# Two mixture-of-experts feed-forward layers with pooling and adaptive layer normalization

A Trainium2 kernel in Tile, and a series of changes to it. Each change is traced through the code, then its result is given.

The kernel pools the tokens of eight batches, runs a first expert layer over five units of token tiles, adapts and normalizes each unit, and scatters every token's two routed rows to the DRAM tensor `xs`. `listed` puts the 128-row expert tiles in slots, and a software pipeline runs `fetch`, `turn`, `hidden` and `output` on each slot, with matmuls on TensorE, activations on ScalarE and elementwise work on VectorE. Outputs below `PLACED` are scattered to `ys`; later ones are summed in PSUM through one-hot `homes` matrices. Finished batches are loaded back from `ys`, added to `resid` and stored. Tile derives the semaphores from recorded accesses, except where `declare_no_dep` removes an edge, and the tail runs in program order under `manual_schedule`.

## The inputs

The reference program's inputs, by name, type and shape:

~~~text
x: float32 [8, 256, 128]
itok_B_0_2: int32 [8]
itok_B_0_8: int32 [8]
L0_cond_W1: float32 [128, 32]
L0_cond_b1: float32 [32]
L0_cond_v: float32 [32]
L0_ffn_gate_weight: float32 [8, 128]
L0_ffn_w1: float32 [8, 512, 128]
L0_ffn_b1: float32 [8, 512]
L0_ffn_w2: float32 [8, 128, 512]
L0_ffn_b2: float32 [8, 128]
L1_cond_W1: float32 [10, 128, 32]
L1_cond_b1: float32 [10, 32]
L1_cond_W2: float32 [10, 32, 128]
L1_cond_b2: float32 [10, 128]
L1_cond_gamma: float32 [10, 128]
L1_cond_beta: float32 [10, 128]
L1_ffn_gate_w: float32 [128, 8]
L1_ffn_w1: float32 [8, 128, 512]
L1_ffn_b1: float32 [8, 512]
L1_ffn_w2: float32 [8, 512, 128]
L1_ffn_b2: float32 [8, 128]
L1_ffn_gamma: float32 [128]
L1_ffn_beta: float32 [128]
~~~

## The kernel

This version passes the check below. Parts that the changes do not touch are left out, as marked.

~~~python
import itertools
from collections import deque
from contextlib import ExitStack
import concourse.bass as bass
import concourse.tile as tile
from concourse import mybir
from concourse.masks import make_identity
from concourse._compat import with_exitstack
F32 = mybir.dt.float32
I32 = mybir.dt.int32
BF16 = mybir.dt.bfloat16
AF = mybir.ActivationFunctionType
ALU = mybir.AluOpType
AX = mybir.AxisListType
SYNC = mybir.DependencyInfo(mybir.DependencyClass.Sync, mybir.DependencyReason.DATA)
SP, PE, DVE = mybir.EngineType.SP, mybir.EngineType.PE, mybir.EngineType.DVE
ACT, POOL = mybir.EngineType.Activation, mybir.EngineType.Pool
PSUM = bass.MemoryType.PSUM
DRAM = bass.MemoryType.DRAM
B, S, D = 8, 256, 128
P = 128
NT = B * S // P
NG = 4
GT = NT // NG
GN = GT * P
UNITS = [(0, 0, 4), (1, 0, 4), (2, 0, 4), (3, 0, 2), (3, 2, 2)]
NU = len(UNITS)
SLOTS = {2: 17, 3: 21, 4: 39}
E, HC = 8, 4
A = 32
LANE = 64
NL = 10
KTH = 4 * 128 * 6 - 1
NEG = -1.0e30
LN_EPS = 1.0e-5
NSCR = 15
RCAP = NT * P
ROWS = E * RCAP
ROW_BITS = 15
RW = D + 2
NSLOT = SLOTS[NU - 1]
SURE = 36
EARLY = 6
FIRST = 4
CLASSES = 3
SETTLED = max(SLOTS[NU - 2] + E, 4 * EARLY + E - 1)
SETTLED_FIRST = max(SLOTS[NU - 2] + E, 4 * FIRST + E - 1)
PLACED = SURE - 4
LATE = B - EARLY
assert PLACED >= SETTLED and LATE * 2 == GT
NOWHERE = 1 << 20
SEARCH = 16
SEARCH_GAP = 3
CHAIN_GAP = 5
GATES_GAP = 16
DRAIN = 4
LEAD = 5
FORWARD = 3
PRIMED = 3
AHEAD = 2
TOGETHER = 4
# ... lines 62 to 68 left out
C_LG = C_B21 + E
C_LB = C_LG + 1
NCOL = C_LB + 1
XW = D + E + 1
def halves(u):
    g, o, nt = UNITS[u]
    b = (g * GT + o) // 2
    return (b, b + 1) if nt == GT else (b, b)
@with_exitstack
def tile_adaln_ffn_d2(ctx: ExitStack, tc: tile.TileContext, x, ptype, lang, cols, b1v,
# ... lines 79 to 81 left out
    const = ctx.enter_context(tc.tile_pool(name="const", bufs=1))
    first = ctx.enter_context(tc.tile_pool(name="first", bufs=E))
    keep = ctx.enter_context(tc.tile_pool(name="keep", bufs=NG))
    work = ctx.enter_context(tc.tile_pool(name="work", bufs=2))
    small = ctx.enter_context(tc.tile_pool(name="small", bufs=4))
    dram = ctx.enter_context(tc.tile_pool(name="dram", bufs=1, space=DRAM))
    psb = ctx.enter_context(tc.tile_pool(name="psb", bufs=4, space=PSUM))
    psy = ctx.enter_context(tc.tile_pool(name="psy", bufs=2, space=PSUM))
    pss = ctx.enter_context(tc.tile_pool(name="pss", bufs=2, space=PSUM))
    xg, xp = [], []
    for g in range(NG):
        xg.append(keep.tile([P, GT, XW], F32, tag="xg", name=f"xg{g}"))
        xp.append(work.tile([P, 2, S], F32, tag="scr", name=f"xp{g}", bufs=NSCR))
    ptb = const.tile([P, B], I32, name="ptb")
    lgi = const.tile([P, B], I32, name="lgi")
    col = const.tile([P, NCOL], F32, name="col")
    bva = const.tile([A, 2], F32, name="bva")
    ident = const.tile([P, P], F32, name="ident")
    beginning = ExitStack()
    beginning.enter_context(tc.manual_schedule(engines={PE, DVE, ACT, POOL}))
    ones = const.tile([P, P], F32, name="ones")
    nc.vector.memset(ones, 1.0)
    make_identity(nc, ident)
    used = const.tile([P, E], F32, name="used")
# ... lines 106 to 108 left out
    for g in range(NG - 1):
        for i, queue in enumerate((nc.sync, nc.scalar)):
            queue.dma_start(out=xp[g][:, i, :], in_=xv[g, i].rearrange("p u d -> p (u d)"))
    nc.sync.dma_start(out=bva, in_=b1v)
    nc.scalar.dma_start(out=xp[NG - 1], in_=xv[NG - 1].rearrange("b p u d -> p b (u d)"))
    nc.sync.dma_start(out=lgi, in_=lang.partition_broadcast(P))
    for g in range(NG):
        for i in range(2):
            nc.sync.dma_start(out=xg[g][:, 2 * i:2 * i + 2, :D], in_=xv[g, i])
    w10s, w20s = [], []
    for e in range(E):
        t = first.tile([P, HC * P], F32, tag="w1", name=f"w10_{e}")
        nc.sync.dma_start(out=t, in_=w10[e])
        w10s.append(t)
        t = first.tile([P, HC, D], F32, tag="w2", name=f"w20_{e}")
        nc.sync.dma_start(out=t, in_=w20[e])
        w20s.append(t)
    for g in range(NG):
        nc.gpsimd.memset(xg[g][:, :, XW - 1:], 1.0)
    of_tile = const.tile([P, 2, 2], F32, name="of_tile")
# ... lines 129 to 132 left out
    hide = work.tile([P, HC, GN], F32, tag="hT", name="hide")[:, :3, :]
# ... lines 134 to 138 left out
    at_home = const.tile([P, B], F32, name="at_home")
# ... lines 140 to 142 left out
    jrow = const.tile([P, 2], F32, name="jrow")
    nc.gpsimd.iota(jrow, pattern=[[1, 2]], base=0, channel_multiplier=2,
                   allow_small_or_imprecise_dtypes=True)
    ptf = const.tile([P, B], F32, name="ptf")
    nc.gpsimd.tensor_copy(ptf, ptb)
    e0 = const.tile([P, B], F32, name="e0")
    nc.gpsimd.tensor_scalar(e0, ptf, 0.0, None, ALU.is_equal)
    e1 = const.tile([P, B], F32, name="e1")
    nc.gpsimd.tensor_scalar(e1, ptf, 1.0, None, ALU.is_equal)
    kind = const.tile([P, B], I32, name="kind")
# ... lines 153 to 158 left out
    for u, (g, o, nt) in enumerate(UNITS):
        la = const.tile([LANE + A + 1, D + 1], F32, name=f"lw2_{u}")
        las.append(la)
        for i, b in enumerate(halves(u)):
            if nt == GT or not i:
                t = const.tile([P, A], F32, name=f"lw1_{b}")
# ... lines 165 to 167 left out
            if nt == GT or not i:
                t = const.tile([P, 2 * D], F32, name=f"lgb_{b}")
                nc.sync.dma_start(out=t, in_=lgb[bass.ds(langs[b], 1), :].rearrange("o w -> (o w)").partition_broadcast(P))
                lgs.append(t)
    logit = const.tile([P, E, NT], F32, name="logit")
    xT, poolT, resid, gd0 = {}, {}, {}, {}
    done = set()
    def scratch(name):
        return work.tile([P, 2, S], F32, tag="scr", name=name, bufs=NSCR)
    front = work.tile([P, HC, GN], F32, tag="hT", name="front").rearrange("p c n -> p (c n)")
# ... lines 178 to 180 left out
    idle = pss.tile([P, GN], F32, tag="sm", name="idle")
    def pass_time(n, weights, rhs):
        for _ in range(n):
            nc.tensor.matmul(idle[:, :rhs.shape[1]], lhsT=weights, rhs=rhs, start=True, stop=True)
    pass_time(6, ones, ones)
    vw = small.tile([P, 2, A], F32, tag="sl", name="vw", bufs=1)
    nc.vector.memset(vw, 0.0)
    bv = const.tile([P, 2], F32, name="bv")
    def turned_tokens(g):
        tp = psb.tile([P, GT, P], F32, tag="big", name=f"xTp{g}")
        for t in range(GT):
            nc.tensor.transpose(tp[:, t, :], xp[g][:, t // 2, t % 2 * P:(t % 2 + 1) * P], ident)
        xT[g] = keep.tile([P, GN], F32, tag="xT", name=f"xT{g}")
        (nc.scalar.copy if g < NG - 1 else nc.vector.tensor_copy)(xT[g], tp.rearrange("p t d -> p (t d)"))
    units, inner, gps = {}, {}, {}
    def products(g):
        units[g] = psb.tile([P, P], F32, tag="big", name=f"units{g}")
        for t in range(GT):
            nc.tensor.matmul(units[g][t * A:(t + 1) * A, :], lhsT=col[:, C_W1:C_W1 + A],
                             rhs=xT[g][:, t * P:(t + 1) * P], start=True, stop=True)
    def bent(g):
        inner[g] = const.tile([P, P], F32, name=f"inner{g}")
        nc.scalar.activation(inner[g], units[g], AF.Tanh, bias=bv[:, 0:1])
    gates_at, gates_of = {}, {}
    def gate_logits(g):
        gates_at[g] = psb.tile([P, P], F32, tag="big", name=f"g0p{g}")
        for t in range(GT):
            nc.tensor.matmul(gates_at[g][t * A:(t + 1) * A, :], lhsT=col[:, C_G0:C_G0 + A],
                             rhs=xT[g][:, t * P:(t + 1) * P], start=True, stop=True)
    def gates_down(g):
        gates_of[g] = work.tile([P, P], F32, tag="gT", name=f"g0s{g}")
        nc.scalar.copy(gates_of[g], gates_at[g])
    def gates_turned(g, space):
        gates_at[g] = space[0].tile([P, GT, A], F32, tag=space[1], name=f"g0t{g}")
        nc.tensor.transpose(gates_at[g].rearrange("p t c -> p (t c)"), gates_of[g], ident)
    def taken(g):
        nc.scalar.copy(xg[g][:, :, D:D + E], gates_at[g][:, :, :E])
    sp = pss.tile([P, S], F32, tag="sm", name="scp")
    def scores(groups):
        for u in range(2):
            for g in groups:
                nc.tensor.matmul(sp[g * A:(g + 1) * A, :].rearrange("b (p u) -> b p u", u=2)[:, :, u],
                                 lhsT=vw[:, u, :], rhs=inner[g], start=True, stop=True)
# ... lines 224 to 227 left out
    bvp = psy.tile([P, 2], F32, tag="y", name="bvp")
# ... lines 229 to 245 left out
    out8 = const.tile([P, 3], F32, name="out8")
    for i, flag in enumerate((e0, e1)):
        own = small.tile([P, B], F32, tag="own", name=f"own{i}", bufs=2)
# ... lines 249 to 252 left out
    cnt = const.tile([P, 2, B], F32, name="cnt")
    def places(jt):
        c1 = small.tile([P, 2], F32, tag="c1", name=f"c1_{jt}")
        nc.vector.tensor_scalar(c1[:, 0:1], jrow[:, jt:jt + 1], float(2 - S), None, ALU.add)
        nc.vector.tensor_scalar(c1[:, 1:2], jrow[:, jt:jt + 1], -1.0, 1.0, ALU.mult, ALU.add)
        nc.vector.tensor_scalar(cnt[:, jt, :], e0, c1[:, 0:1], float(S - 1), ALU.mult, ALU.add)
        nc.vector.scalar_tensor_tensor(cnt[:, jt, :], e1, c1[:, 1:2], cnt[:, jt, :], ALU.mult, ALU.add)
    def table(b):
        return nc.values_load(kind[0:1, b:b + 1], engines=(DVE,), min_val=0, max_val=2,
                              skip_runtime_bounds_check_because="2 - 2 e0 - e1, of flags")
    tables = {0: table(0)}
    places(0)
    slp = psy.tile([P, NG, 2, 2], F32, tag="y", name="slp")
# ... lines 266 to 268 left out
    sl = const.tile([P, NG, 2, 2], F32, name="sl")
# ... lines 270 to 284 left out
    tops = [psb.tile([P, S], F32, tag="big", name="top0"), pss.tile([P, S], F32, tag="sm", name="top1")]
    idle = pss.tile([P, GN], F32, tag="sm", name="idle2")
    for g in range(1, NG):
        pair = psb.tile([P, 2, S], F32, tag="big", name=f"tops{g}")
# ... lines 289 to 298 left out
    def probs(b):
        g, i = b // 2, b % 2
        m = scratch(f"probs{b}")
        at = tables.pop(b) if b in tables else table(b)
        nc.vector.tensor_tensor(m, hide[:, bass.ds(at, 1), :].rearrange("p k (t j) -> p (k t) j", t=2),
                                tops[b].unsqueeze(1).to_broadcast([P, 2, S]), ALU.subtract)
        for lt in range(2):
            nc.scalar.activation(m[:, lt, :], m[:, lt, :], AF.Exp, bias=sl[:, g, lt, i:i + 1])
        masks[b] = m
    pooled = {}
    def pool(b, space):
        m, g, i = masks[b], b // 2, b % 2
        pp = space[0].tile([P, 2, XW], F32, tag=space[1], name=f"poolp{b}")
        for jt in range(2):
            for lt in range(2):
                nc.tensor.matmul(pp[:, jt, :], lhsT=m[:, lt, jt * P:(jt + 1) * P], rhs=xg[g][:, 2 * i + lt, :],
                                 start=(lt == 0), stop=(lt == 1))
        pooled[b] = pp
    def scaled(b):
        pp = pooled[b]
        rs = small.tile([P, 2], F32, tag="rs", name=f"rs{b}")
        nc.vector.tensor_tensor(rs, pp[:, :, XW - 1], cnt[:, :, b], ALU.mult)
        nc.vector.reciprocal(rs, rs)
        pooled[b] = scratch(f"pooled{b}")[:, :, :D]
        nc.vector.tensor_tensor(pooled[b], pp[:, :, :D], rs.unsqueeze(2).to_broadcast([P, 2, D]), ALU.mult)
        nc.vector.tensor_tensor(logit.rearrange("p e t -> p t e")[:, 2 * b:2 * b + 2, :], pp[:, :, D:D + E],
                                rs.unsqueeze(2).to_broadcast([P, 2, E]), ALU.mult)
    def turned(g, space):
        tp = space[0].tile([P, GT, P], F32, tag=space[1], name=f"poolTp{g}")
        for t in range(GT):
            nc.tensor.transpose(tp[:, t, :], pooled[2 * g + t // 2][:, t % 2, :], ident)
        poolT[g] = keep.tile([P, GN], F32, tag="poolT", name=f"poolT{g}")
        nc.vector.tensor_copy(poolT[g], tp.rearrange("p t d -> p (t d)"))
        done.add(("pool", g))
# ... lines 333 to 336 left out
    BIG, Y, SM = (psb, "big"), (psy, "y"), (pss, "sm")
# ... lines 338 to 349 left out
    def poolings():
        pool(7, SM)
        for b in (2, 3, 7):
            scaled(b)
        yield
        yield
        for g in range(1, NG):
            turned(g, SM)
            yield
            yield
    nhalf = const.tile([P, GT], F32, name="nhalf")
    begin = nc.gpsimd.memset(nhalf, -0.5)
    tc.add_manual_dep(begin.ins, apart.ins.name, SYNC, reason="leaves the vector engine its port until then")
    rank = const.tile([P, E], F32, name="rank")
    nc.gpsimd.iota(rank, pattern=[[-1, E]], base=E, channel_multiplier=0,
                   allow_small_or_imprecise_dtypes=True)
    tri = const.tile([P, P], BF16, name="tri")
# ... lines 367 to 369 left out
    one16 = const.tile([P, P], BF16, name="one16")
    nc.gpsimd.memset(one16, 1.0)
    eoff = const.tile([P, E], F32, name="eoff")
    nc.gpsimd.iota(eoff, pattern=[[RCAP, E]], base=0, channel_multiplier=0,
                   allow_small_or_imprecise_dtypes=True)
    dest = const.tile([P, 2, NT], I32, name="dest")
    nc.gpsimd.iota(dest.rearrange("p s (n t) -> p s n t", t=2), pattern=[[1, 2], [4 * P, B], [2, 2]], base=0,
                   channel_multiplier=4)
    full = const.tile([P, NT], F32, name="full")
    nc.gpsimd.iota(full, pattern=[[P, NT]], base=P, channel_multiplier=0,
                   allow_small_or_imprecise_dtypes=True)
    begun = const.tile([P, NT], F32, name="begun")
    nc.gpsimd.iota(begun, pattern=[[P, NT]], base=1, channel_multiplier=0,
                   allow_small_or_imprecise_dtypes=True)
    upto = const.tile([P, E, E], F32, name="upto")
# ... lines 385 to 387 left out
    kth = const.tile([P, NSLOT], F32, name="kth")
    nc.gpsimd.iota(kth, pattern=[[1, NSLOT]], base=0, channel_multiplier=0,
                   allow_small_or_imprecise_dtypes=True)
    empty = work.tile([P, GT, RW], F32, tag="zr", name="empty", bufs=4)
    nc.gpsimd.memset(empty, 0.0)
    steps = const.tile([P, SEARCH + 1, 3], I32, name="steps")
# ... lines 394 to 403 left out
    nowhere = const.tile([P, GT], F32, name="nowhere")
    nc.gpsimd.memset(nowhere, float(NOWHERE))
    has = [const.tile([LANE + A + 1, S], F32, name=f"ha{i}") for i in range(2)]
# ... lines 407 to 410 left out
    b2p = pss.tile([E, P], F32, tag="sm", name="b2p")
    nc.tensor.transpose(b2p, col[:, C_B21:C_B21 + E], ident)
    b2r = const.tile([E, P], F32, name="b2r")
    nc.vector.tensor_copy(b2r, b2p)
    def rows_to_dram(src, n, name):
        tp = pss.tile([P, P], F32, tag="sm", name=f"gTp_{name}")
        nc.tensor.transpose(tp[:n, :], src, ident)
        ts = work.tile([P, P], F32, tag="gT", name=f"gT_{name}")
        nc.vector.tensor_copy(ts[:n, :], tp[:n, :])
        d = dram.tile([n, P], F32, name=f"gd_{name}")
        nc.gpsimd.dma_start(out=d, in_=ts[:n, :])
        return d
    def threshold():
        lflat = logit.rearrange("p e t -> p (e t)")
        def below(values, name):
            n = values.shape[1]
            c = small.tile([P, 3], BF16, tag="kc", name=f"kc_{name}")
            for i in range(n):
                flags = small.tile([P, P], BF16, tag="flags", name=f"fl_{name}_{i}", bufs=2)
                with nc.allow_low_precision("counts up to 128, which bf16 holds exactly"):
                    nc.vector.tensor_scalar(flags, lflat, values[:, i:i + 1], None, ALU.is_lt, ALU.add,
                                            accum_out=c[:, i:i + 1])
            tot = pss.tile([P, 3], F32, tag="sm", name=f"kt_{name}")
            nc.tensor.matmul(tot[:, :n], lhsT=one16, rhs=c[:, :n], start=True, stop=True)
            return tot[:, :n]
        tot = below(steps.bitcast(F32)[:, SEARCH, 0:1], "s")
        found = small.tile([P, 1], I32, tag="found", name="found_s")
        nc.vector.tensor_scalar(found, tot, float(KTH), -1.0, ALU.is_gt, ALU.mult)
        for k, low in enumerate((*range(29, 0, -2), 0)):
            n = 3 if low else 1
            trial = small.tile([P, 3], I32, tag="tr", name=f"tr_{low}")[:, :n]
# ... lines 442 to 445 left out
            ok = small.tile([P, 3], F32, tag="ok", name=f"ok_{low}")[:, :n]
            up = small.tile([P, 1], F32, tag="up", name=f"up_{low}")
            nc.vector.tensor_scalar(ok, tot, float(KTH), None, ALU.is_le, ALU.add, accum_out=up)
            bits = small.tile([P, 1], I32, tag="bits", name=f"bits_{low}")
            nc.vector.tensor_scalar(bits, up, float(1 << low), None, ALU.mult)
            after = small.tile([P, 1], I32, tag="found", name=f"found_{low}")
            nc.vector.tensor_tensor(after, found, bits, ALU.bitwise_xor)
            found = after
        gate = const.tile([P, P], F32, name="gate")
# ... lines 455 to 458 left out
    def tokens_first(src, nt, name):
        tp = pss.tile([P, GT, P], F32, tag="sm", name=name)
        for t in range(nt):
            nc.tensor.transpose(tp[:, t, :], src[:, t * P:(t + 1) * P], ident)
        return tp[:, :nt, :]
    def normed(src, dst, name, wait=0):
        nt = src.shape[1]
        mv = small.tile([P, GT, 2], F32, tag="mv", name=f"mv_{name}")
        for t in range(nt):
            st = small.tile([P, 6], F32, tag="st", name=f"st_{name}_{t}")
# ... lines 469 to 472 left out
        ve = small.tile([P, GT], F32, tag="ve", name=f"ve_{name}")[:, :nt]
        nc.vector.tensor_scalar(ve, mv[:, :nt, 1], LN_EPS, None, ALU.add)
        rstd = small.tile([P, GT], F32, tag="rstd", name=f"rstd_{name}")[:, :nt]
# ... lines 476 to 486 left out
    def over_experts(v):
        return v.unsqueeze(2).to_broadcast([P, v.shape[1], E])
    def top_one(v, name):
        nt = v.shape[1]
        mx = small.tile([P, GT], F32, tag="mx", name=f"mx_{name}")[:, :nt]
        nc.vector.tensor_reduce(mx, v, AX.X, ALU.max)
        s = small.tile([P, GT, E], F32, tag="s", name=f"s_{name}")[:, :nt, :]
        nc.vector.tensor_tensor(s, v, over_experts(mx), ALU.is_equal)
        nc.vector.tensor_tensor(s, s, rank.unsqueeze(1).to_broadcast([P, nt, E]), ALU.mult)
        ms = small.tile([P, GT], F32, tag="ms", name=f"ms_{name}")[:, :nt]
        nc.vector.tensor_reduce(ms, s, AX.X, ALU.max)
        oh = small.tile([P, GT, E], F32, tag="oh", name=f"oh_{name}")[:, :nt, :]
        nc.vector.tensor_tensor(oh, s, over_experts(ms), ALU.is_equal)
        return oh, mx
    xs = dram.tile([ROWS + GT * P, RW], F32, name="xs")
    ys = dram.tile([2 * NT * P, D], F32, name="ys")
    last, lists, scatters, tiles = [None], {}, [], []
    holding = const.tile([P, CLASSES - 1, E], F32, name="holding")
    b2d = dram.tile([E, P], F32, name="b2d")
    b2all = const.tile([P, E, D], F32, name="b2all")
    w21 = const.tile([P, E, HC * D], F32, name="w21")
# ... lines 508 to 517 left out
    def cumulated(f, name):
        shape = [P, CLASSES, E, E]
        c3 = small.tile(shape, F32, tag="c3", name=f"c3_{name}", bufs=1)
        nc.vector.tensor_tensor(c3, upto.unsqueeze(1).to_broadcast(shape), f.unsqueeze(2).to_broadcast(shape), ALU.mult)
        cf = small.tile([P, CLASSES, E], F32, tag="cf", name=f"cf_{name}", bufs=2)
        nc.vector.tensor_reduce(cf, c3, AX.X, ALU.add)
        for i in range(1, CLASSES):
            nc.vector.tensor_scalar(cf[:, i, :], cf[:, i, :], cf[:, i - 1, E - 1:], None, ALU.add)
        return cf
    def tiles_of(counts, edges, name, f=None):
        c2 = small.tile([P, E, NT], F32, tag="c2", name=f"c2_{name}", bufs=1)
        nc.vector.tensor_tensor(c2, counts.unsqueeze(2).to_broadcast([P, E, NT]),
                                edges.unsqueeze(1).to_broadcast([P, E, NT]), ALU.is_ge)
        if f is None:
            f = small.tile([P, E], F32, tag="f", name=f"nf_{name}", bufs=2)
        nc.vector.tensor_reduce(f, c2, AX.X, ALU.add)
        return f
    def listed(f, cf, first, k0, k1, name, skip=0):
        n, ne, counted = k1 - k0, CLASSES * E, kth[:, skip:skip + k1 - k0]
        shape = [P, n, ne]
        past = small.tile(shape, F32, tag="past", name=f"past_{name}", bufs=1)
        nc.vector.tensor_tensor(past, counted.unsqueeze(2).to_broadcast(shape),
                                cf.rearrange("p i e -> p (i e)").unsqueeze(1).to_broadcast(shape), ALU.is_ge)
        ek = small.tile([P, n], F32, tag="ek", name=f"ek_{name}", bufs=1)
# ... lines 542 to 544 left out
        step = small.tile([P, ne], F32, tag="step", name=f"step_{name}", bufs=1)
# ... lines 546 to 550 left out
        row = small.tile([P, n], F32, tag="row", name=f"row_{name}", bufs=1)
# ... lines 552 to 558 left out
        rows = const.tile([P, 2, n], I32, name=f"rows_{name}")
# ... lines 560 to 562 left out
    def adapt(u, acc):
# ... lines 564 to 566 left out
        x2T = work.tile([P, GN], F32, tag="x2T", name=f"x2T{u}")[:, :n]
# ... lines 568 to 570 left out
        x2 = work.tile([P, GT, D], F32, tag="x2", name=f"x2_{u}")[:, :nt, :]
# ... lines 572 to 574 left out
        hp = psb.tile([LANE + A, S], F32, tag="big", name=f"adp{u}")[:, :m]
# ... lines 576 to 582 left out
        dps = [psb.tile([P, 2, D], F32, tag="big", name=f"dp{u}_{i}") for i in range(2)]
# ... lines 584 to 588 left out
        z = work.tile([P, GT, D], F32, tag="xr", name=f"xr{u}")[:, :nt, :]
        for i in range(2):
            part = slice(i * nt // 2, (i + 1) * nt // 2)
            nc.vector.tensor_tensor(z[:, part, :], dps[i][:, :nt // 2, :], x2[:, part, :], ALU.add)
        yield
        last_unit = u == NU - 1
        yield from normed(z, z, f"l{u}", int(last_unit))
        if not last_unit:
            yield
        for i, b in enumerate(batches):
# ... lines 599 to 602 left out
        zr = [work.tile([P, GT, RW], F32, tag="zr", name=f"zr{u}_{s}", bufs=4)[:, :nt, :] for s in range(2)]
        zn = zr[0][:, :, :D]
        yield from normed(z, zn, f"f{u}", 3 * last_unit)
        if nt == GT:
            resid[g] = keep.tile([P, GT, D], F32, tag="xT", name=f"resid{g}")
        elif not o:
            resid[g] = const.tile([P, GT, D], F32, name=f"resid{g}")
        r = resid[g][:, o:o + nt, :]
        nc.gpsimd.tensor_tensor(r, x2, z, ALU.add)
        if not last_unit:
            nc.scalar.copy(zr[1][:, :, :D], zn)
        for s in range(2):
            nc.gpsimd.tensor_copy(zr[s].bitcast(I32)[:, :, D], dest[:, s, t0:t0 + nt])
        for _ in range(CHAIN_GAP if nt == GT else not last_unit):
            yield
        zp = psb.tile([P, GT, P], F32, tag="big", name=f"znp{u}")[:, :nt, :]
        for t in range(nt):
            nc.tensor.transpose(zp[:, t, :], zn[:, t, :], ident)
        if nt == GT:
            zt = keep.tile([P, GN], F32, tag="poolT", name=f"znT{u}")
        else:
            zt = work.tile([P, n], F32, tag="znT", name=f"znT{u}", bufs=1)
        nc.vector.tensor_scalar(zt, zp.rearrange("p t d -> p (t d)"), col[:, C_LG:C_LG + 1],
                                col[:, C_LB:C_LB + 1], ALU.mult, ALU.add)
        yield
        if not last_unit:
            yield
        if nt == GT:
            lq = pss.tile([P, P], F32, tag="sm", name=f"l1q{u}")
            for t in range(nt):
                nc.tensor.matmul(lq[t * A:(t + 1) * A, :], lhsT=col[:, C_G1:C_G1 + A], rhs=zt[:, t * P:(t + 1) * P],
                                 start=True, stop=True)
            ls = work.tile([P, P], F32, tag="gT", name=f"l1s{u}")
            nc.vector.tensor_copy(ls, lq)
            yield
            yield
            lp = pss.tile([P, GT, A], F32, tag="sm", name=f"l1p{u}")
            nc.tensor.transpose(lp.rearrange("p t c -> p (t c)"), ls, ident)
            lp = lp[:, :, :E]
        else:
            lp = pss.tile([P, GT, E], F32, tag="sm", name=f"l1p{u}")[:, :nt, :]
            for t in range(nt):
                nc.tensor.matmul(lp[:, t, :], lhsT=zt[:, t * P:(t + 1) * P], rhs=col[:, C_G1:C_G1 + E],
                                 start=True, stop=True)
        lg = small.tile([P, GT, E], F32, tag="ex", name=f"lg{u}")[:, :nt, :]
        nc.vector.tensor_copy(lg, lp)
        oh1, l1 = top_one(lg, f"p{u}")
        yield
        rest = small.tile([P, GT, E], F32, tag="ex2", name=f"rest{u}")[:, :nt, :]
# ... lines 652 to 654 left out
        th = small.tile([P, GT], F32, tag="den", name=f"th{u}")[:, :nt]
# ... lines 656 to 659 left out
        sel = small.tile([P, GT, E], BF16, tag="sel", name=f"sel{u}")[:, :nt, :]
        nc.vector.tensor_tensor(sel, oh1, oh2, ALU.add)
        sofar = small.tile([P, GT + 1, E], BF16, tag="sofar", name=f"sofar{u}", bufs=2)[:, :nt + 1, :]
# ... lines 663 to 671 left out
        kp = pss.tile([P, GT + 1, E], F32, tag="sm", name=f"kp{u}")[:, :nt + 1, :]
        flat = kp.rearrange("p t e -> p (t e)")
        nc.tensor.matmul(flat, lhsT=one16, rhs=sofar.rearrange("p t e -> p (t e)"), start=True, stop=False)
        nc.tensor.matmul(flat[:, :nt * E], lhsT=tri, rhs=sel.rearrange("p t e -> p (t e)"), start=False, stop=True)
        for s in range(2):
            nc.vector.tensor_scalar(zr[s][:, :, D + 1], th, 0.5 - s, 0.5, ALU.mult, ALU.add)
        yield
        at = small.tile([P, GT, E], F32, tag="at", name=f"at_{u}")[:, :nt, :]
        nc.vector.tensor_tensor(at, kp[:, :nt, :], eoff.unsqueeze(1).to_broadcast([P, nt, E]), ALU.add)
        if u in SLOTS:
            counts = small.tile([P, E], F32, tag="counts", name=f"counts{u}", bufs=2)
            nc.vector.tensor_copy(counts, kp[:, nt, :])
        for i, n0 in enumerate((FIRST, EARLY)):
            if t0 + nt == 2 * n0:
                some = small.tile([P, E], F32, tag="some", name=f"some{i}", bufs=1)
                nc.vector.tensor_copy(some, kp[:, nt, :])
                tiles_of(some, begun, f"some{i}", holding[:, i, :])
        for s, oh in enumerate((oh1, oh2)):
            wh = small.tile([P, GT, E], F32, tag="s", name=f"wh{u}_{s}")[:, :nt, :]
            nc.vector.tensor_tensor(wh, oh, at, ALU.mult)
            pos = small.tile([P, GT], I32, tag="pos", name=f"pos{u}_{s}")[:, :nt]
            with nc.allow_low_precision("whole numbers below 2 ** 24"):
                nc.vector.tensor_reduce(pos, wh, AX.X, ALU.add)
            for t in range(nt):
# ... lines 696 to 699 left out
                tc.add_to_no_dep_group("scattered", move.ins)
                scatters.append((u, move.ins.name))
                tc.add_to_no_dep_group(f"scattered {u}", move.ins)
                for v in range(u):
                    if v in SLOTS:
                        tc.declare_no_dep(move.ins, group=f"loads {v}", reason="full tiles get no more rows")
            yield
        if u in SLOTS:
            k0, k1 = SLOTS.get(u - 1, 0), SLOTS[u]
            f = tiles_of(counts, begun if u == NU - 1 else full, str(u))
            at2, f2, new = (small.tile([P, CLASSES, E], F32, tag=t, name=f"{t}{u}", bufs=1) for t in ("at2", "f2", "new"))
# ... lines 711 to 716 left out
            cf = cumulated(f2, str(u))
            lists[u] = listed(f2, cf, at2, k0, min(k1, SURE), str(u))
            if u == NU - 1:
                total = const.tile([P, 1], I32, name="total")
                nc.vector.tensor_copy(total, cf[:, CLASSES - 1, E - 1:])
                tiles.append(total)
                lists[NU] = listed(f2, cf, at2, SURE, k1, "rest", SURE - k0)
            if u < NU - 1:
                nc.vector.tensor_tensor(new, cf, f2, ALU.subtract)
# ... lines 726 to 732 left out
    def run(key, steps):
        yield from steps
        done.add(key)
    ready = itertools.count(-GATES_GAP)
    gates0 = []
    def pump():
        if gd0:
            n = next(ready)
            if not n:
                gates0.append(gd0[0])
            if waiting and n >= 0 and n % DRAIN == 0:
                waiting.popleft()()
        if behind:
            if next(behind[0], done) is done:
                behind.popleft()
    def finished(key):
        while key not in done:
            pump()
    def layer(name, act, sources, w1s, w2s, cb1, cb2, gates, before, then, early):
        accs, missing = {}, [E] * NU
        def accumulate(u, e, y, bias):
            g, o, nt = UNITS[u]
            n, t0 = nt * P, e * NT + g * GT + o
            gbc = work.tile([P, GN], F32, tag="gbc", name=f"gbc_{name}{u}_{e}", bufs=4)[:, :n]
            nc.sync.dma_start(out=gbc, in_=gates[0][t0:t0 + nt, :].rearrange("t p -> (t p)").partition_broadcast(P))
            begun = u in accs
            if not begun:
                accs[u] = work.tile([P, GN], F32, tag="acc", name=f"acc_{name}{u}", bufs=3)[:, :n]
            part = work.tile([P, GN], F32, tag="part", name=f"part_{name}{u}_{e}")[:, :n] if begun else accs[u]
            if bias is None:
                nc.vector.tensor_tensor(part, y, gbc, ALU.mult)
            else:
                nc.vector.scalar_tensor_tensor(part, y, bias, gbc, ALU.add, ALU.mult)
            if begun:
                nc.vector.tensor_tensor(accs[u], accs[u], part, ALU.add)
            missing[u] -= 1
            if not missing[u]:
                behind.append(run((name, u), then(u, accs[u])))
        def second(u, e, hT):
            nt = UNITS[u][2]
            n = nt * P
            yp = psy.tile([P, GN], F32, tag="y", name=f"yp_{name}{u}_{e}")[:, :n]
# ... lines 775 to 781 left out
            else:
                y = scratch(f"y_{name}{u}_{e}").rearrange("p a b -> p (a b)")[:, :n]
                nc.scalar.activation(y, yp, AF.Identity, bias=b2)
                waiting.append(lambda u=u, e=e, y=y: accumulate(u, e, y, None))
        due = deque()
        for u, (g, o, nt) in enumerate(UNITS):
            n = nt * P
            finished((before, g))
            for e in range(E):
                hT = work.tile([P, HC, GN], F32, tag="hT", name=f"hT_{name}{u}_{e}")[:, :, :n]
                for c in range(HC):
                    hp = psb.tile([P, GN], F32, tag="big", name=f"hp_{name}{u}_{e}_{c}")[:, :n]
# ... lines 794 to 799 left out
                if due:
                    second(*due.popleft())
                due.append((u, e, hT))
        early()
        second(*due.popleft())
    def listing(k):
        return min(u for u in SLOTS if k < SLOTS[u])
    def slot(k):
        u = listing(k)
        return (lists[NU], k - SURE) if k >= SURE else (lists[u], k - SLOTS.get(u - 1, 0))
    def expert(k, *engines):
        rows, i = slot(k)
        return nc.values_load(rows[0:1, 1, i:i + 1], engines=engines, min_val=0, max_val=E - 1,
                              skip_runtime_bounds_check_because="at most E - 1, a sum of flags")
    weights = {}
    def first_products(k):
        rows, i = slot(k)
        both = nc.values_load(rows[0:1, 0, i:i + 1], engines=(SP,), min_val=0, max_val=((E - 1) << ROW_BITS) + ROWS,
                              skip_runtime_bounds_check_because="at most E - 1, and at most ROWS")
        at = (both & ((1 << ROW_BITS) - 1)).with_bounds(min_val=0, max_val=ROWS)
        ek = (both >> ROW_BITS).with_bounds(min_val=0, max_val=E - 1)
        wt = first.tile([P, HC * P], F32, tag="w1", name=f"wt{k}")
        nc.sync.dma_start(out=wt, in_=w11d.rearrange("e p w -> (e p) w")[bass.ds(ek * P, P), :])
        return at, wt
    def fetch(k):
        u = listing(k)
        for j in range(k, k + FORWARD if k == SLOTS[NU - 2] else k + 1):
            if j not in weights:
                weights[j] = first_products(j)
        at, wt = weights.pop(k)
        xt = work.tile([P, RW], F32, tag="xt", name=f"xt{k}", bufs=LEAD + 2 * AHEAD + 6)
        move = nc.sync.dma_start(out=xt, in_=xs[bass.ds(at, P), :])
        for v, name in scatters if k in (0, *SLOTS.values()) else ():
            if v <= u:
                tc.add_manual_dep(move.ins, name, SYNC, reason="rows of full tiles")
        for v in range(u + 1, NU):
            tc.declare_no_dep(move.ins, group=f"scattered {v}", reason="full tiles get no more rows")
        tc.add_to_no_dep_group(f"loads {u}", move.ins)
        return k, xt, wt
    numbers = {}
    def number(k, engine):
        if (k, engine) not in numbers:
            rows, i = slot(k)
            n = min(TOGETHER, (SLOTS[listing(k)] if k >= SURE else min(SLOTS[listing(k)], SURE)) - k)
            _, some = nc.values_load_multi_w_load_instructions(
                rows[0:1, 1, i:i + n], engines=(engine,), min_val=0, max_val=E - 1,
                skip_runtime_bounds_check_because="at most E - 1, a sum of flags")
            numbers.update(zip([(j, engine) for j in range(k, k + n)], some))
        return numbers[k, engine]
    b1all = col[:, C_B11:C_B11 + E * HC].rearrange("p (e c) -> p e c", e=E)
    def turn(k, xt, wt):
        tp = pss.tile([P, P], F32, tag="sm", name=f"xtp{k}")
        nc.tensor.transpose(tp, xt[:, :D], ident)
        xc = work.tile([P, P], F32, tag="xc", name=f"xc{k}", bufs=AHEAD + 3)
        nc.scalar.activation(xc, tp, AF.Identity, bias=col[:, C_LB:C_LB + 1], scale=col[:, C_LG:C_LG + 1])
        if k >= PLACED:
            home(k, xt)
        return k, xt, wt, xc
    def hidden(k, xt, wt, xc):
        hp = psb.tile([P, HC, P], F32, tag="big", name=f"hps{k}")
        hT = work.tile([P, HC, P], F32, tag="scr", name=f"hs{k}", bufs=NSCR)
        b2 = work.tile([P, GN], F32, tag="gbc", name=f"b2_{k}", bufs=4)[:, :D]
        nc.vector.tensor_tensor(b2, b2all[:, bass.ds(number(k, DVE), 1), :].rearrange("p o d -> p (o d)"),
                                xt[:, D + 1:D + 2].to_broadcast([P, D]), ALU.mult)
        for c in range(HC):
            nc.tensor.matmul(hp[:, c, :], lhsT=wt[:, c * P:(c + 1) * P], rhs=xc, start=True, stop=True)
        for c in range(HC):
            nc.scalar.activation(hT[:, c, :], hp[:, c, :], AF.Gelu, bias=b1all[:, bass.ds(number(k, ACT), 1), c])
        return k, xt, hT, b2
    def output(k, xt, hT, b2):
        ek = expert(k, PE)
        yp = psy.tile([P, D], F32, tag="y", name=f"yps{k}")
        for c in range(HC):
            nc.tensor.matmul(yp, lhsT=hT[:, c, :], rhs=w21[:, bass.ds(ek, 1), c * D:(c + 1) * D],
                             start=(c == 0), stop=(c == HC - 1))
        yt = first.tile([P, HC, D], F32, tag="w2", name=f"yt{k}")[:, 0, :]
        nc.vector.scalar_tensor_tensor(yt, yp, xt[:, D + 1:D + 2], b2, ALU.mult, ALU.add)
        if k >= PLACED:
            return k, yt
        move = nc.gpsimd.indirect_dma_start(
            out=ys, out_offset=bass.IndirectOffsetOnAxis(ap=xt.bitcast(I32)[:, D:D + 1], axis=0),
            in_=yt, in_offset=None, bounds_check=2 * NT * P - 1, oob_is_err=False)
        tc.declare_no_dep(move.ins, group="outputs", reason="no two outputs share a row")
        tc.add_to_no_dep_group("outputs", move.ins)
        for settled, n0, n1 in ((SETTLED_FIRST, 0, FIRST), (SETTLED, FIRST, EARLY)):
            if k >= settled:
                tc.declare_no_dep(move.ins, group=f"settled {n1}", reason="no more outputs for these batches")
            if k == settled - 1:
                for n in range(n0, n1):
                    load(n, slice(0, 2), nc.sync, f"settled {n1}")
    yv = ys.rearrange("(n p t s) d -> n p t (s d)", n=B, t=2, s=2)
    of = out.rearrange("b (p u) d -> b p u d", u=2)
    loaded = deque()
    def load(n, part, queue, group=None):
        y = work.tile([P, 2, 2 * D], F32, tag="scr", name=f"yg{n}_{part.start}", bufs=NSCR)[:, part, :]
        move = queue.dma_start(out=y, in_=yv[n, :, part, :])
        if group:
            tc.add_to_no_dep_group(group, move.ins)
        loaded.append((n, part, y))
    def add():
        n, part, y, o = taken_up()
        nc.vector.tensor_tensor(o, y[:, :, :D], o, ALU.add)
        nc.vector.tensor_tensor(o, o, y[:, :, D:], ALU.add)
        return n, o
    def taken_up():
        n, part, y = loaded.popleft()
        return n, part, y, resid[n // 2][:, n % 2 * 2:n % 2 * 2 + 2, :]
    def store(queue, n, o):
        queue.dma_start(out=of[n], in_=o)
    homes = {}
    def home(k, xt):
        even = small.tile([P, 1], I32, tag="even", name=f"even{k}", bufs=2)
        move = nc.vector.tensor_scalar(even, xt.bitcast(I32)[:, D:D + 1], -2, None, ALU.bitwise_and)
        if k < SURE:
            tc.keep_in_program_order(move)
        at = small.tile([P, 1], F32, tag="atf", name=f"atf{k}", bufs=2)
        nc.vector.tensor_copy(at, even)
        tag, bufs = (("acc", 3), ("part", 2))[k == PLACED]
        homes[k] = work.tile([P, GN], F32, tag=tag, name=f"home{k}", bufs=bufs)
        move = nc.vector.tensor_scalar(homes[k], places[0], at, None, ALU.is_equal)
        if k < SURE:
            tc.keep_in_program_order(move)
    def brought(k, yt, sums, begin, ends=0):
        for i in range(GT):
            nc.tensor.matmul(sums[i // 2][:, i % 2, :], lhsT=homes[k][:, i * P:(i + 1) * P], rhs=yt,
                             start=begin and i % 2 == 0, stop=i // 2 < ends and i % 2 == 1)
    def pairs(name):
        return [psb.tile([P, 2, D], F32, tag="big", name=f"{name}{i}") for i in range(LATE)]
    places = []
    fetched, flipped, hid = deque(), deque(), deque()
    def proceed(ahead, between=lambda: None):
        if len(flipped) > ahead:
            hid.append(hidden(*flipped.popleft()))
        between()
        if len(hid) > ahead:
            output(*hid.popleft())
    def ahead(k):
        if k < SURE:
            finished(("first", listing(k)))
            fetched.append(fetch(k))
    def early():
        for k in range(LEAD + PRIMED):
            ahead(k)
        for _ in range(PRIMED):
            flipped.append(turn(*fetched.popleft()))
    behind.append(run("poolings", poolings()))
    behind.append(run("threshold", threshold()))
    layer("first", AF.Gelu_apprx_tanh, poolT, w10s, w20s, C_B10, C_B20, gates0, "pool", adapt,
          early)
    for _ in range(AHEAD):
        hid.append(hidden(*flipped.popleft()))
    for k in range(PRIMED, SURE):
        ahead(k + LEAD)
        if k == SLOTS[NU - 2]:
            while len(flipped) > 1 or len(hid) > 1:
                proceed(1)
        if k == SETTLED - 1:
            places.append(work.tile([P, GN], F32, tag="part", name="places"))
            tc.keep_in_program_order(nc.gpsimd.iota(
                places[0], pattern=[[4 * P, LATE], [2, 2], [4, P]], base=EARLY * 4 * P, channel_multiplier=0,
                allow_small_or_imprecise_dtypes=True))
            more = nc.values_load(tiles[0][0:1, 0:1], engines=(SP, PE, DVE, ACT, POOL), min_val=0, max_val=NSLOT,
                                  skip_runtime_bounds_check_because="a count of tiles")
        flipped.append(turn(*fetched.popleft()))
        pump()
        proceed(AHEAD, pump)
# ... lines 966 to 968 left out
    ending.enter_context(tc.manual_schedule(engines={PE, DVE, ACT, POOL, SP}))
    hid.append(hidden(*flipped.popleft()))
    for n in range(EARLY, B):
        load(n, slice(0, 2), nc.sync)
    store(nc.sync, *add())
    placed = [output(*hid.popleft())]
    store(nc.sync, *add())
    placed.append(output(*hid.popleft()))
    hid.append(hidden(*flipped.popleft()))
    late = pairs("late")
    store(nc.sync, *add())
    placed.append(output(*hid.popleft()))
    brought(*placed[0], late, True)
    store(nc.sync, *add())
    placed.append(output(*hid.popleft()))
    for k in range(1, SURE - PLACED):
        brought(*placed[k], late, False, LATE * (k == SURE - PLACED - 1))
    for _ in range(FIRST, EARLY):
        store(nc.sync, *add())
    lasts = [add() for _ in range(LATE)]
    for queue, (n, o), some in zip((nc.sync, nc.scalar), lasts, late):
        nc.vector.tensor_tensor(o, some, o, ALU.add)
        store(queue, n, o)
    with tc.If(more > SURE - SLOTS[NU - 2]):
        rest = pairs("rest")
        for k in range(SURE, NSLOT):
            brought(*output(*hidden(*turn(*fetch(k)))), rest, k == SURE, LATE * (k == NSLOT - 1))
        for (n, o), some in zip(lasts, rest):
            nc.vector.tensor_tensor(o, some, o, ALU.add)
            store(nc.sync, n, o)
    ending.close()
def kernel(**inputs):
# ... lines 1001 to 1006 left out
    def rows(a):
        return a.reshape(E, HC, P).transpose(2, 0, 1).reshape(P, E * HC)
# ... lines 1009 to 1032 left out
    for name, a in arrays.items():
        a = _np.ascontiguousarray(a)
        ins[f"in_{name}_dram"] = a
        args.append(nc.dram_tensor(f"in_{name}_dram", a.shape, _mybir.dt.from_np(a.dtype), kind="ExternalInput").ap())
    args.append(nc.dram_tensor("out_0_dram", (B, S, D), F32, kind="ExternalOutput").ap())
# ... lines 1038 to 1042 left out
~~~

## The check

Each version is built for the chip and then run in the instruction-level simulator with its race detector on. The run must end, and the outputs must be finite and agree with the reference within bounds. A version can fail by a data race (a PSUM bank conflict among them), a semaphore race, a deadlock, NaN or inf, wrong values, a read of memory that it has not written, or a refusal by the build. The simulator fills memory that was never written with NaN and refuses most reads of bytes that still belong to an earlier tile. Tile gives a tile its slot at its first write; tiles of one tag take their slots in the order in which the code first writes them, while other ready work may be reordered; a deadlock over slots is found when the kernel is built.

## Change 1, to the kernel above

~~~diff
--- before.py
+++ after.py
@@ -978,12 +978,14 @@
     late = pairs("late")
     store(nc.sync, *add())
     placed.append(output(*hid.popleft()))
-    brought(*placed[0], late, True)
-    store(nc.sync, *add())
+    for k in range(SURE - PLACED - 3):
+        brought(*placed[k], late, not k)
+    for _ in range(2):
+        store(nc.sync, *add())
     placed.append(output(*hid.popleft()))
-    for k in range(1, SURE - PLACED):
+    for k in range(SURE - PLACED - 3, SURE - PLACED):
         brought(*placed[k], late, False, LATE * (k == SURE - PLACED - 1))
-    for _ in range(FIRST, EARLY):
+    for _ in range(5, EARLY):
         store(nc.sync, *add())
     lasts = [add() for _ in range(LATE)]
     for queue, (n, o), some in zip((nc.sync, nc.scalar), lasts, late):
~~~

The change puts `brought` for `placed[0]` in a loop, moves the fifth `store(nc.sync, *add())` ahead of the last placed `output`, and starts the later store loop at 5. Two things are to be checked: whether exactly `EARLY` entries leave `loaded` before `lasts` is formed, and whether the load that the fifth `add` reads can complete without any instruction issued after that `add`.

`output(28)` appends batches 0 to 3 to `loaded`, `output(30)` appends 4 and 5, and the tail's `range(EARLY, B)` appends 6 and 7. Before `lasts`, the tail runs `store(nc.sync, *add())` three times singly, twice in `range(2)` and once in `range(5, EARLY)`. Each `add` pops the left end, so 3 + 2 + 1 = 6 entries leave and `lasts` receives batches 6 and 7, those that `late` sums. `range(SURE - PLACED - 3)` is `range(1)`, so `placed[0]` alone begins the sums and the second loop brings the other three.

The fifth `add` takes batch 4. Its load is issued inside `output(30)`, before the tail, and reads rows of `ys` that outputs 0 to 30 write. `output(31)` is exempted through the group `settled 6`, and outputs from `PLACED`, 32, write no `ys`.

For its `scr` slot, the earlier tiles whose last reader is still to come are those of batches 0 to 3, `hs31` and `hs32`: six of 15. Nothing issued after the `add` feeds this load.

Verdict: it passes the check.

Result: the version passed the check.

## Change 2, on top of change 1

~~~diff
--- before.py
+++ after.py
@@ -41,11 +41,11 @@
 NSLOT = SLOTS[NU - 1]
 SURE = 36
 EARLY = 6
-FIRST = 4
+FIRST = 3
 CLASSES = 3
 SETTLED = max(SLOTS[NU - 2] + E, 4 * EARLY + E - 1)
 SETTLED_FIRST = max(SLOTS[NU - 2] + E, 4 * FIRST + E - 1)
-PLACED = SURE - 4
+PLACED = SURE - 5
 LATE = B - EARLY
 assert PLACED >= SETTLED and LATE * 2 == GT
 NOWHERE = 1 << 20
@@ -682,9 +682,9 @@
             counts = small.tile([P, E], F32, tag="counts", name=f"counts{u}", bufs=2)
             nc.vector.tensor_copy(counts, kp[:, nt, :])
         for i, n0 in enumerate((FIRST, EARLY)):
-            if t0 + nt == 2 * n0:
+            if t0 < 2 * n0 <= t0 + nt:
                 some = small.tile([P, E], F32, tag="some", name=f"some{i}", bufs=1)
-                nc.vector.tensor_copy(some, kp[:, nt, :])
+                nc.vector.tensor_copy(some, kp[:, 2 * n0 - t0, :])
                 tiles_of(some, begun, f"some{i}", holding[:, i, :])
         for s, oh in enumerate((oh1, oh2)):
             wh = small.tile([P, GT, E], F32, tag="s", name=f"wh{u}_{s}")[:, :nt, :]
@@ -914,7 +914,7 @@
             tc.keep_in_program_order(move)
         at = small.tile([P, 1], F32, tag="atf", name=f"atf{k}", bufs=2)
         nc.vector.tensor_copy(at, even)
-        tag, bufs = (("acc", 3), ("part", 2))[k == PLACED]
+        tag, bufs = {PLACED: ("part", 2), PLACED + 1: ("x2T", 2)}.get(k, ("acc", 3))
         homes[k] = work.tile([P, GN], F32, tag=tag, name=f"home{k}", bufs=bufs)
         move = nc.vector.tensor_scalar(homes[k], places[0], at, None, ALU.is_equal)
         if k < SURE:
@@ -925,14 +925,14 @@
                              start=begin and i % 2 == 0, stop=i // 2 < ends and i % 2 == 1)
     def pairs(name):
         return [psb.tile([P, 2, D], F32, tag="big", name=f"{name}{i}") for i in range(LATE)]
-    places = []
+    places, placed = [], []
     fetched, flipped, hid = deque(), deque(), deque()
     def proceed(ahead, between=lambda: None):
         if len(flipped) > ahead:
             hid.append(hidden(*flipped.popleft()))
         between()
         if len(hid) > ahead:
-            output(*hid.popleft())
+            placed.append(output(*hid.popleft()))
     def ahead(k):
         if k < SURE:
             finished(("first", listing(k)))
@@ -971,7 +971,8 @@
     for n in range(EARLY, B):
         load(n, slice(0, 2), nc.sync)
     store(nc.sync, *add())
-    placed = [output(*hid.popleft())]
+    placed = [p for p in placed if p]
+    placed.append(output(*hid.popleft()))
     store(nc.sync, *add())
     placed.append(output(*hid.popleft()))
     hid.append(hidden(*flipped.popleft()))
~~~

The change sets `FIRST` to 3, takes the counts for `holding` from an inner column of `kp`, and keeps a fifth tile's output in `placed` by lowering `PLACED`. Two things are to be checked: whether `kp[:, 2 * n0 - t0, :]` holds the required counts wherever `holding` is consumed, and whether `places` and all five `homes` keep their slots until their last reads.

`kp` receives `one16` with `sofar` over `nt + 1` columns, then `tri` with `sel` over the first `nt`. `at` adds `eoff` to those as each row's own position, so column j counts the earlier tiles plus the rows on lower partitions of tile j. The bound 6 is met only in unit 1 (column 2), and 12 only in unit 2 (column 4, outside `tri`); both precede the first `listed`. Partition 0 has no lower partition, so column 2 is exact there. Vector lanes have no cross-lane path (the Trainium skill, "VectorE: DVE Perf Modes"), and of the listing's results the register loads read only `rows[0:1, ...]` and `tiles[0][0:1, 0:1]`. The needed counts are right.

`places` is written at `k` 30, before `turn(31)`. `places` and `home31` fill the two `part` slots, `home32` takes one of two `x2T` slots, and `home33` to `home35` take the three `acc` slots. `finished(("first", 4))` precedes `fetch(21)`, so the earlier tiles' readers are already issued. Later only `home36` to `home38`, in the `tc.If`, use one of these tags, `acc`, and by then every `brought` of the five `homes` is issued, so all six stay until their last reads.

Verdict: it passes the check.

Result: the version passed the check.

## Change 3, to the kernel above

~~~diff
--- before.py
+++ after.py
@@ -41,7 +41,7 @@
 NSLOT = SLOTS[NU - 1]
 SURE = 36
 EARLY = 6
-FIRST = 4
+FIRST = 5
 CLASSES = 3
 SETTLED = max(SLOTS[NU - 2] + E, 4 * EARLY + E - 1)
 SETTLED_FIRST = max(SLOTS[NU - 2] + E, 4 * FIRST + E - 1)
@@ -890,8 +890,11 @@
     yv = ys.rearrange("(n p t s) d -> n p t (s d)", n=B, t=2, s=2)
     of = out.rearrange("b (p u) d -> b p u d", u=2)
     loaded = deque()
+    brought_back = []
     def load(n, part, queue, group=None):
-        y = work.tile([P, 2, 2 * D], F32, tag="scr", name=f"yg{n}_{part.start}", bufs=NSCR)[:, part, :]
+        if not brought_back:
+            brought_back.extend(work.tile([P, 2, 2 * D], F32, tag="scr", name=f"yg{m}", bufs=NSCR) for m in range(B))
+        y = brought_back[n][:, part, :]
         move = queue.dma_start(out=y, in_=yv[n, :, part, :])
         if group:
             tc.add_to_no_dep_group(group, move.ins)
@@ -979,7 +982,8 @@
     store(nc.sync, *add())
     placed.append(output(*hid.popleft()))
     brought(*placed[0], late, True)
-    store(nc.sync, *add())
+    for _ in range(FIRST - 3):
+        store(nc.sync, *add())
     placed.append(output(*hid.popleft()))
     for k in range(1, SURE - PLACED):
         brought(*placed[k], late, False, LATE * (k == SURE - PLACED - 1))
~~~

The change sets `FIRST` to 5, creates all the `yg` tiles at the first `load`, and issues `FIRST - 3` stores after the first `brought`. Two things are to be checked: whether `t0 + nt == 2 * n0` is met by some unit for each `n0`, so all of `holding` is written, and whether the `brought_back` tiles take `scr` slots without blocking the remaining `hs` tiles.

`dest[:, s, t0:t0 + nt]` indexes the 16 token tiles, so the five `UNITS` end at 4, 8, 12, 14 and 16. The condition `t0 + nt == 2 * n0` now asks for 10 and 12. Unit 2 ends at 12 and fills `holding[:, 1, :]`. No unit ends at 10, which falls inside unit 2's tiles 8 to 11. `tiles_of(some, begun, f"some{i}", holding[:, i, :])` is the only printed writer of `holding`, so row 0, eight values on every partition, stays unwritten.

`holding` has `CLASSES - 1` rows, the bounds that split the tiles among the `CLASSES` rows of `f2`. Unit 2, the first in `SLOTS`, forms that split after this loop, in lines left out, and reads row 0 before anything has written it.

`work.tile` gives the `brought_back` tiles no slot; each takes one when its `load` writes it. From batch 0's tile to `hs35` the code first writes 13 `scr` tiles, within 15 slots, so the remaining `hs` tiles are not blocked. That place holds, and it comes long after the read of `holding`.

Verdict: it reads memory that it has not written, or goes out of bounds.

Result: the version read memory that it had not written, or went out of bounds.

~~~text
RuntimeError: Attempt to read data for sbuf tensor holding_609 (id: 124) accessed memory that's partially uninitialized
~~~

## Change 4, to the kernel above

~~~diff
--- before.py
+++ after.py
@@ -41,7 +41,7 @@
 NSLOT = SLOTS[NU - 1]
 SURE = 36
 EARLY = 6
-FIRST = 4
+FIRST = 5
 CLASSES = 3
 SETTLED = max(SLOTS[NU - 2] + E, 4 * EARLY + E - 1)
 SETTLED_FIRST = max(SLOTS[NU - 2] + E, 4 * FIRST + E - 1)
@@ -682,9 +682,9 @@
             counts = small.tile([P, E], F32, tag="counts", name=f"counts{u}", bufs=2)
             nc.vector.tensor_copy(counts, kp[:, nt, :])
         for i, n0 in enumerate((FIRST, EARLY)):
-            if t0 + nt == 2 * n0:
+            if t0 < 2 * n0 <= t0 + nt:
                 some = small.tile([P, E], F32, tag="some", name=f"some{i}", bufs=1)
-                nc.vector.tensor_copy(some, kp[:, nt, :])
+                nc.vector.tensor_copy(some, kp[:, 2 * n0 - t0, :])
                 tiles_of(some, begun, f"some{i}", holding[:, i, :])
         for s, oh in enumerate((oh1, oh2)):
             wh = small.tile([P, GT, E], F32, tag="s", name=f"wh{u}_{s}")[:, :nt, :]
@@ -890,8 +890,11 @@
     yv = ys.rearrange("(n p t s) d -> n p t (s d)", n=B, t=2, s=2)
     of = out.rearrange("b (p u) d -> b p u d", u=2)
     loaded = deque()
+    brought_back = []
     def load(n, part, queue, group=None):
-        y = work.tile([P, 2, 2 * D], F32, tag="scr", name=f"yg{n}_{part.start}", bufs=NSCR)[:, part, :]
+        if not brought_back:
+            brought_back.extend(work.tile([P, 2, 2 * D], F32, tag="scr", name=f"yg{m}", bufs=NSCR) for m in range(B))
+        y = brought_back[n][:, part, :]
         move = queue.dma_start(out=y, in_=yv[n, :, part, :])
         if group:
             tc.add_to_no_dep_group(group, move.ins)
~~~

The change sets `FIRST` to 5, fills `holding` from a `kp` column that may lie inside a unit, and creates all the `yg` tiles at the first `load`. Two things are to be checked: whether `kp[:, 2 * n0 - t0, :]` holds the required counts wherever `holding` is consumed, and whether the stores before `lasts` take exactly `EARLY` entries from `loaded`.

`2 * n0` is 10 and 12, and only unit 2 (`t0` 8, `nt` 4) satisfies `t0 < 2 * n0 <= t0 + nt`, so it fills both rows of `holding` before its own listing. Column 4 is outside the `tri` matmul and holds full totals. Column 2 also counts rows on lower partitions of its tile; partition 0 has none, and `rows[0:1, ...]` and `tiles[0][0:1, 0:1]` are all that the register loads read of the listing's results. The counts are right where they are consumed.

`loaded` receives batches 0 to 4 in `output(28)`, 5 in `output(30)`, and 6 and 7 in the tail. Before `lasts`, four single `store(nc.sync, *add())` lines run, then `range(FIRST, EARLY)`, which is now `range(5, 6)`. That is 4 + 1 = 5 entries, batches 0 to 4.

`lasts` therefore takes batches 5 and 6. They receive the `late` sums, although `places` starts at `EARLY * 4 * P` and those sums belong to 6 and 7. The entry for batch 7 stays in `loaded`. Both `store` loops over `lasts` write only `of[5]` and `of[6]`, so `of[7]` is never written and that batch of the output remains NaN.

Verdict: it produces NaN or inf.

Result: the version produced NaN or inf.

~~~text
output 0 (8, 256, 128): relative error nan (under 2e-2 is asked for); farthest at (7, 0, 0): nan for 1.002533197402954; 32768 of 262144 elements are not finite
~~~

## Change 5, to the kernel above

~~~diff
--- before.py
+++ after.py
@@ -41,7 +41,7 @@
 NSLOT = SLOTS[NU - 1]
 SURE = 36
 EARLY = 6
-FIRST = 4
+FIRST = 5
 CLASSES = 3
 SETTLED = max(SLOTS[NU - 2] + E, 4 * EARLY + E - 1)
 SETTLED_FIRST = max(SLOTS[NU - 2] + E, 4 * FIRST + E - 1)
@@ -682,9 +682,9 @@
             counts = small.tile([P, E], F32, tag="counts", name=f"counts{u}", bufs=2)
             nc.vector.tensor_copy(counts, kp[:, nt, :])
         for i, n0 in enumerate((FIRST, EARLY)):
-            if t0 + nt == 2 * n0:
+            if t0 < 2 * n0 <= t0 + nt:
                 some = small.tile([P, E], F32, tag="some", name=f"some{i}", bufs=1)
-                nc.vector.tensor_copy(some, kp[:, nt, :])
+                nc.vector.tensor_copy(some, kp[:, 2 * n0 - t0, :])
                 tiles_of(some, begun, f"some{i}", holding[:, i, :])
         for s, oh in enumerate((oh1, oh2)):
             wh = small.tile([P, GT, E], F32, tag="s", name=f"wh{u}_{s}")[:, :nt, :]
@@ -890,8 +890,11 @@
     yv = ys.rearrange("(n p t s) d -> n p t (s d)", n=B, t=2, s=2)
     of = out.rearrange("b (p u) d -> b p u d", u=2)
     loaded = deque()
+    brought_back = []
     def load(n, part, queue, group=None):
-        y = work.tile([P, 2, 2 * D], F32, tag="scr", name=f"yg{n}_{part.start}", bufs=NSCR)[:, part, :]
+        if not brought_back:
+            brought_back.extend(work.tile([P, 2, 2 * D], F32, tag="scr", name=f"yg{m}", bufs=NSCR) for m in range(B))
+        y = brought_back[n][:, part, :]
         move = queue.dma_start(out=y, in_=yv[n, :, part, :])
         if group:
             tc.add_to_no_dep_group(group, move.ins)
@@ -979,7 +982,8 @@
     store(nc.sync, *add())
     placed.append(output(*hid.popleft()))
     brought(*placed[0], late, True)
-    store(nc.sync, *add())
+    for _ in range(FIRST - 3):
+        store(nc.sync, *add())
     placed.append(output(*hid.popleft()))
     for k in range(1, SURE - PLACED):
         brought(*placed[k], late, False, LATE * (k == SURE - PLACED - 1))
~~~

The change sets `FIRST` to 5, fills `holding` from a possibly inner `kp` column, creates the `yg` tiles together, and issues `FIRST - 3` stores after the first `brought`. Two things are to be checked: whether `kp[:, 2 * n0 - t0, :]` holds the required counts wherever `holding` is consumed, and whether exactly `EARLY` entries leave `loaded` before `lasts`, each with its load able to complete.

Unit 2 (`t0` 8, `nt` 4) is the only one with `t0 < 2 * n0 <= t0 + nt` for 10 and for 12, and it writes both rows of `holding` before the listing that follows. For 12 the column is 4, a total without `tri`. For 10 it is column 2, which `at` also uses as a row's position: earlier tiles plus lower partitions of the tile. On partition 0 the second part is zero, and of the listing's results the register loads take `rows[0:1, ...]` and `tiles[0][0:1, 0:1]` only. The counts that are consumed are exact.

`loaded` gets batches 0 to 4 in `output(28)`, 5 in `output(30)`, and 6 and 7 in the tail. Three single stores, `range(FIRST - 3)` with two and `range(5, 6)` with one take six; `lasts` gets 6 and 7.

`SETTLED_FIRST` is max(29, 27), still 29, so batches 0 to 4 need outputs up to 28, and batch 5 up to 30, all issued before the tail. Loads 6 and 7 need outputs up to 31. `work.tile` takes no slot before the load's write, and from batch 0's tile to `hs35` only 13 tiles share the 15 `scr` slots. Every load can complete.

Verdict: it passes the check.

Result: the version passed the check.

## Change 6, on top of change 2

~~~diff
--- before.py
+++ after.py
@@ -682,9 +682,9 @@
             counts = small.tile([P, E], F32, tag="counts", name=f"counts{u}", bufs=2)
             nc.vector.tensor_copy(counts, kp[:, nt, :])
         for i, n0 in enumerate((FIRST, EARLY)):
-            if t0 < 2 * n0 <= t0 + nt:
+            if t0 + nt == 2 * n0:
                 some = small.tile([P, E], F32, tag="some", name=f"some{i}", bufs=1)
-                nc.vector.tensor_copy(some, kp[:, 2 * n0 - t0, :])
+                nc.vector.tensor_copy(some, kp[:, nt, :])
                 tiles_of(some, begun, f"some{i}", holding[:, i, :])
         for s, oh in enumerate((oh1, oh2)):
             wh = small.tile([P, GT, E], F32, tag="s", name=f"wh{u}_{s}")[:, :nt, :]
@@ -890,8 +890,11 @@
     yv = ys.rearrange("(n p t s) d -> n p t (s d)", n=B, t=2, s=2)
     of = out.rearrange("b (p u) d -> b p u d", u=2)
     loaded = deque()
+    brought_back = []
     def load(n, part, queue, group=None):
-        y = work.tile([P, 2, 2 * D], F32, tag="scr", name=f"yg{n}_{part.start}", bufs=NSCR)[:, part, :]
+        if not brought_back:
+            brought_back.extend(work.tile([P, 2, 2 * D], F32, tag="scr", name=f"yg{m}", bufs=NSCR) for m in range(B))
+        y = brought_back[n][:, part, :]
         move = queue.dma_start(out=y, in_=yv[n, :, part, :])
         if group:
             tc.add_to_no_dep_group(group, move.ins)
~~~

The change fills `holding` only where a unit ends at `2 * n0`, from the last column of `kp`, and creates all the `yg` tiles at the first `load`. Two things are to be checked: whether the `brought_back` tiles take `scr` slots without blocking the remaining `hs` tiles, and whether every row `holding[:, i, :]` is written for the current `FIRST` and `EARLY` before it is read.

`brought_back.extend(...)` calls `work.tile` eight times inside `output(28)`, but a tile gets its slot at its first write, which here is its own `load` DMA. The code's order of first writes is batches 0 to 2, `hs31`, `hs32`, batches 3 to 5, `hs33`, `hs34`, batches 6 and 7, `hs35`. Those are 13 tiles for `NSCR`, 15, and the `hs` tiles before them are read by outputs up to 30. The `hs` tiles are not blocked.

`FIRST` is 3 and `EARLY` is 6 in the version it starts from, so `t0 + nt == 2 * n0` asks for 6 and 12. The five `UNITS` end at 4, 8, 12, 14 and 16. Unit 2 fills `holding[:, 1, :]`. The bound 6 lies inside unit 1, tiles 4 to 7, so no unit executes the `tiles_of` call for `i` 0, and no other printed line writes `holding`.

Unit 2 is the first in `SLOTS`. To divide its tiles over the `CLASSES` rows of `f2` it needs both bounds, and row 0 of `holding` is read while still unwritten on all partitions.

Verdict: it reads memory that it has not written, or goes out of bounds.

Result: the version read memory that it had not written, or went out of bounds.

~~~text
RuntimeError: Attempt to read data for sbuf tensor holding_609 (id: 124) accessed memory that's partially uninitialized
~~~
